# Relational graph message passing with hyperbolic mixing over block-sorted edges

A Trainium2 kernel in raw Bass, and a series of changes to it. Each change is traced through the code, then its result is given.

Preparation sorts 200000 edges by node block: the DVE builds one-hots, the PE ranks them in PSUM, and Pool scatters four-word records into `payload`. SP loads the records back in 52 groups of 32 tiles, and `types` turns relation ids into rows: the DVE compares, the PE transposes and multiplies, ACT copies, and SP stores `rel_rows`. The passes then run over the groups: Pool gathers rows, the PE fetches head rows through transposed one-hots, the DVE and ACT form messages, and `sum_group` adds them by block in PSUM, from where the DVE adds them into `acc`. Halves `h` of `pay`, `rows` and `onehot` alternate between groups. Counting semaphores with computed thresholds order the engines, and `meet` joins all five between phases.

## The inputs

The reference program's inputs, by name, type and shape:

~~~text
x: float32 [12500, 64]
src: int32 [200000]
dst: int32 [200000]
edge_type_33: int32 [200000]
edge_weight1: float32 [200000, 1]
L0_gnn_relation_emb: float32 [32, 64]
L1_gnn_msg_W: float32 [2, 64, 129]
L1_gnn_msg_b: float32 [2, 64]
L1_gnn_gru_Wih: float32 [2, 192, 64]
L1_gnn_gru_bih: float32 [2, 192]
L1_gnn_gru_Whh: float32 [2, 192, 64]
L1_gnn_gru_bhh: float32 [2, 192]
L2_gnn_W1_l: float32 [64, 16]
L2_gnn_b1: float32 [16]
L2_gnn_W1_r: float32 [64, 16]
L2_gnn_W2_l: float32 [16, 64]
L2_gnn_b2: float32 [64]
L2_gnn_W2_r: float32 [16, 64]
L3_gnn_W1_l: float32 [128, 64]
L3_gnn_b1: float32 [128]
L3_gnn_W1_r: float32 [128, 64]
L3_gnn_W2_l: float32 [64, 128]
L3_gnn_b2: float32 [64]
L3_gnn_W2_r: float32 [64, 128]
~~~

## The kernel

This version passes the check below. Parts that the changes do not touch are left out, as marked.

~~~python
import concourse.bass as bass
from concourse import mybir
from contextlib import ExitStack
FP32 = mybir.dt.float32
BF16 = mybir.dt.bfloat16
I32 = mybir.dt.int32
I16 = mybir.dt.int16
ALU = mybir.AluOpType
ACT = mybir.ActivationFunctionType
AX = mybir.AxisListType
P = 128
D = 64
N = 12500
NB = -(-N // P)
LAST = N - (NB - 1) * P
E = 200000
EP, EC = 125, E // 125
R = 32
G = 32
QG = G // 4
HG = G // 2
ANSWERS = 6
MIXES = 3
GROUPS = 52
TILES = GROUPS * G
assert TILES >= E // P + NB and GROUPS % 2 == 0
ITERS = GROUPS // 2
W = D + 2
TW = 100
C_EE, C_NE, C_A, C_PP = 96, 97, 98, 99
RW = D + 2
CH = 5
HC = 40
NCH = HC // CH
GITERS = EC // HC // 2
KB = 7
NITERS = NB // KB
assert NITERS * KB == NB
MIN_NORM = 1e-15
MAX_NORM = 1.0 - 0.004
ARTANH_MAX = 1.0 - 1e-7
LN_EPS = 1e-5
PASSES = 8
AHEAD = (2, 2)
SLOTS = 56
def build(nc, a, out):
    ctx = ExitStack()
    with ctx:
        def sb(name, shape, dt=FP32):
            return ctx.enter_context(nc.sbuf_tensor(name, shape, dt))
        def sem(name):
            return ctx.enter_context(nc.semaphore(name))
        payload = [nc.dram_tensor(f"payload_{k}", (TILES * P, 4), I32, kind="Internal").ap() for k in ("src", "dst")]
        block_rows = [nc.dram_tensor(f"block_rows_{k}", (1, TILES), I16, kind="Internal").ap() for k in ("src", "dst")]
        rel_rows = nc.dram_tensor("rel_rows", (GROUPS, P, G * RW), FP32, kind="Internal").ap()
        table_hyp = nc.dram_tensor("table_hyp", (NB * P, TW), FP32, kind="Internal").ap()
        table_lin = nc.dram_tensor("table_lin", (NB * P, D), FP32, kind="Internal").ap()
        x_room = sb("xs", [P, NB + 1, D])
        xs = x_room[:, 0:NB, :]
        acc = sb("acc", [P, NB + HG - 1, D])
        tab = sb("tab", [P, NB, TW])
        rows = sb("rows", [P, 2, G, TW])
        onehot = sb("onehot", [P, 2, G, P])
        head0 = sb("head0", [P, G, TW])
        rel0 = sb("rel0", [P, G, RW])
        msg = sb("msg", [P, G, D])
        type_hot = sb("type_hot", [P, 2, G, R])
        sel_t = sb("sel_t", [P, 2, 4 * P])
        pay = sb("pay", [P, 2, G, 4], I32)
        sc = sb("sc", [P, SLOTS, G])
        blocks = sb("blocks", [1, TILES], I16)
# ... lines 72 to 113 left out
        TPP = TILES // P
# ... lines 115 to 117 left out
        tile_cmp = flat_rows[:, 4900:4900 + TPP * NB].rearrange("p (t b) -> p t b", b=NB)
        flat_msg = msg[:, :, :].rearrange("p a b -> p (a b)")
        fill = flat_msg.bitcast(I32)[:, 0:G * 4].rearrange("p (t k) -> p t k", k=4)
        rel_sq = flat_msg[:, 512:512 + 4 * D].rearrange("p (a b) -> p a b", b=D)
        early = head0[:, :, :].rearrange("p t c -> p (t c)")
        key_early = early.bitcast(I32)[0:EP, 0:EC]
        type_early = early.bitcast(BF16)[0:EP, 2 * EC:3 * EC]
        key_hot = early.bitcast(BF16)[0:EP, 0:HC * P].rearrange("p (c n) -> p c n", n=P)
        none_early = early.bitcast(BF16)[0:EP, 3 * EC:4 * EC]
        hot = flat_hot
        def part(width, at=[0]):
            v = hot[:, at[0]:at[0] + KB * width].rearrange("p (b c) -> p b c", c=width)
            at[0] += KB * width
            return v
        st_us, st_xs = [part(P), part(P)], [part(D + 3), part(D + 3)]
        st_uT, st_xT, st_hT, st_g, st_o = part(P), part(P), part(P), part(256), part(D)
        st_u = st_us[0]
        HB = NB // 2
        sq_early = flat_hot[:, 4000:4000 + HB * D].rearrange("p (b d) -> p b d", d=D)
        q_in = [flat_hot[:, 4000:4000 + KB * P].rearrange("p (b c) -> p b c", c=P), st_u]
        q_turned = [flat_hot[:, 5000:5000 + KB * P].rearrange("p (b c) -> p b c", c=P), st_uT]
        pair = [ctx.enter_context(nc.psum_tensor(f"pair{i}", [P, 1024], FP32)) for i in range(4)]
        bank = [pair[i // 2][:, 512 * (i % 2):512 * (i % 2) + 512] for i in range(8)]
        ps_sel, ps_head = (bank[0], bank[2]), bank[3]
        ps_types, ps_rel = bank[0], (bank[3], bank[0])
        ps_iota = bank[1][:, 0:P]
        ps_mix = bank[1][:, P:2 * P].rearrange("p (k t) -> p k t", k=4)
        ps_weight = bank[0][:, 0:NB]
        ps_half = [p[:, :] for p in pair[2:4]]
        ps_sort_iota = bank[2][:, 3 * P:4 * P]
        ps_degree = [bank[7][:, P * k:P * k + NB] for k in range(2)]
        ps_total = [bank[0], bank[3]]
        ps_q = [(bank[4], bank[5], bank[6]), (bank[0], bank[1], bank[2])]
        tick = {k: sem(f"tick_{k}") for k in ("sp", "pool", "dve", "act", "pe")}
        arrived = sem("arrived")
        loads = sem("loads")
        consts_here = sem("consts_here")
        src_here = sem("src_here")
        edges_here = sem("edges_here")
        filled = sem("filled")
        rows_here = sem("rows_here")
        stores = sem("stores")
        cleared = sem("cleared")
        x_again = sem("x_again")
        S = {}
        for k in range(2):
            for n in ("hist_counted", "count_hot", "start_ready", "ranked", "rank_read", "staged", "hot_ready", "key_hot", "degree_read"):
                S[n, k] = sem(f"{n}_{k}")
            S["sent", k] = [sem(f"sent_{k}_{h}") for h in range(2)]
            for n in ("norms_asked", "norms_done", "q_staged", "q_transposed", "q_copied", "q_made", "q_kept"):
                S[n, k] = sem(f"{n}_{k}")
        loaded = [sem(f"loaded_{h}") for h in range(2)]
        rel_moved = [sem(f"rel_moved_{h}") for h in range(2)]
        types_made, types_turned, types_kept, rel_made, rel_kept = (
            sem(x) for x in ("types_made", "types_turned", "types_kept", "rel_made", "rel_kept"))
        hot_made, rows_free, accumulated, scattered = (sem(x) for x in ("hot_made", "rows_free", "accumulated", "scattered"))
        LOADED, HOT, FREE, ADDED, SUMMED = ITERS * 16, GROUPS * 2, GROUPS + 2, GROUPS * 2 + 2, GROUPS * 2
        for n in range(PASSES):
            S["gathered", n] = [sem(f"gathered_{n}_{h}") for h in range(2)]
            if n < 2:
                for m in ("transposed", "sel_copied", "fetched", "fetch_copied", "asked", "answered", "coefficients", "mixed"):
                    S[m, n] = sem(f"{m}_{n}")
        for n in range(3):
            for m in ("blk_staged", "blk_transposed", "blk_copied", "blk_mid", "blk_mid_kept", "blk_made", "blk_act", "blk_act2", "blk_back"):
                S[m, n + 10] = sem(f"{m}_{n}")
        block = ctx.enter_context(nc.Block())
        EPB = 5
        def over(v, w):
            return v.unsqueeze(2).to_broadcast([v.shape[0], v.shape[1], w])
        def meet(eng, k):
            eng.drain().then_inc(arrived, 1)
            eng.wait_ge(arrived, EPB * k)
        def await_reg(eng, who, s, v):
            eng.wait_ge(s, v)
            eng.sem_inc(tick[who], 1)
        def half(u):
            return slice(HG * u, HG * u + HG)
        pv = [p.rearrange("(g q t) k -> g q t k", q=P, t=G) for p in payload]
        b_next = 1
        BN = {}
# ... lines 198 to 202 left out
        def run(n):
            q = [next(slot) for _ in range(n)][0]
            return sc[:, q:q + n, :]
        NN, YY, Q4, RN, T1, T2, BB, CC, CN, NR, DN, RD = (run(n) for n in (2, 2, 4, 2, 2, 2, 2, 4, 2, 2, 2, 2))
        PA, PB, MS, EW, EO, SQ, RS = (run(n) for n in (2, 2, 2, 4, 4, 2, 2))
        OM, KC, XY, DD, DC, U1, U2, U3, A1, B1 = (run(1)[:, 0, :] for _ in range(10))
        @block.sync
        def _(sp):
# ... lines 211 to 217 left out
            with sp.Fori(0, GROUPS) as g:
                for k in range(2):
                    sp.dma_start(pv[k][bass.ds(g, 1)].rearrange("a q t k -> (a q) t k"), fill).then_inc(filled, 16)
            sp.wait_ge(cleared, 2)
            sp.dma_start(relT[:, :], a["relT"]).then_inc(loads, 16)
# ... lines 223 to 232 left out
            def load_rowoff(k):
                sp.dma_start(blocks[0:1, :], block_rows[k]).then_inc(rows_here, 16)
                sp.wait_ge(rows_here, 16 * (k + 1))
            def load_pay(k, i, h):
                sp.dma_start(pay[:, h, :, :],
                             pv[k][bass.ds(2 * i + h, 1)].rearrange("a q t k -> (a q) t k")).then_inc(loaded[h], 16)
            def load_rel(i, h):
                sp.dma_start(rel[h].rearrange("p t c -> p (t c)"),
                             rel_rows[bass.ds(2 * i + h, 1)].rearrange("a q c -> (a q) c")).then_inc(rel_moved[h], 16)
            def store_rel(i, h):
                await_reg(sp, "sp", rel_kept, 2 * QG * i + (QG * h + QG))
                sp.dma_start(rel_rows[bass.ds(2 * i + h, 1)].rearrange("a q c -> (a q) c"),
                             rel[h].rearrange("p t c -> p (t c)")).then_inc(rel_moved[h], 16)
            def types_pair(i, free):
                for h in range(2):
                    if free:
                        await_reg(sp, "sp", types_made, 2 * i + (h - 1))
                    load_pay(0, i, h)
                for h in range(2):
                    store_rel(i, h)
            def run_pass(m, k):
                if m < 2:
                    for h in range(2):
                        sp.wait_ge(rows_free, m * FREE + h + 1)
                        load_pay(k, 0, h)
                        load_rel(0, h)
                with sp.Fori(1 if m < 2 else 0, ITERS) as i:
                    for h in range(2):
                        await_reg(sp, "sp", rows_free, 2 * i + (m * FREE + h + 1))
                        load_pay(k, i, h)
                        if m < 2:
                            await_reg(sp, "sp", S["mixed", m], MIXES * 2 * i + MIXES * (h - 1))
                            load_rel(i, h)
                sp.wait_ge(loaded[1], (m + 2) * LOADED)
                sp.wait_ge(loaded[0], (m + 2) * LOADED)
                meet(sp, BN[f"pass{m}"])
            def store_table(dst, srcv):
                nonlocal stored
                sp.dma_start(dst.rearrange("(b p) c -> p b c", p=P), srcv).then_inc(stores, 16)
                stored += 16
                sp.wait_ge(stores, stored)
            load_rowoff(0)
            for h in range(2):
                sp.wait_ge(S["sent", 0][h], GITERS * HC * 16)
            types_pair(0, False)
            with sp.Fori(1, NITERS + 2) as i:
                types_pair(i, True)
            sp.wait_ge(S["q_kept", 0], NITERS)
            store_table(table_hyp, tab[:, :, :])
            with sp.Fori(NITERS + 2, ITERS) as i:
                types_pair(i, True)
            for h in range(2):
                sp.wait_ge(rel_moved[h], LOADED)
            meet(sp, BN["prep0"])
            run_pass(0, 0)
            sp.wait_ge(S["q_kept", 1], NITERS)
            store_table(table_hyp, tab[:, :, :])
            meet(sp, BN["hop0"])
            run_pass(1, 0)
            sp.wait_ge(cleared, 3)
            sp.dma_start(xs[:, 0:NB - 1, :], a["x"][0:(NB - 1) * P, :].rearrange("(b p) d -> p b d", p=P)).then_inc(x_again, 16)
            sp.dma_start(xs[0:LAST, NB - 1, :], a["x"][(NB - 1) * P:N, :]).then_inc(x_again, 16)
            for t in range(2):
                sp.dma_start(w_cnt[D + 1:D + 2, t, :], a["L1_gnn_msg_b"][t:t + 1, :]).then_inc(x_again, 16)
                sp.dma_start(w_cnt[D + 2:D + 3, t, :], a["msg_WT"][t, 2 * D:2 * D + 1, :]).then_inc(x_again, 16)
                sp.dma_start(w_msg[:, t, :], a["msg_WT"][t, 0:2 * D, :]).then_inc(x_again, 16)
# ... lines 299 to 341 left out
        def _(pool):
            pool.wait_ge(filled, 2 * GROUPS * 16)
            for k in range(2):
                sent = S["sent", k]
                with pool.Fori(0, GITERS) as i:
                    for h in range(2):
                        await_reg(pool, "pool", S["staged", k], 2 * i + (h + 1))
                        for c in range(HC):
                            pool.indirect_dma_start(
                                out=payload[k][:, :], out_offset=bass.IndirectOffsetOnAxis(ap=addr[:, h, c:c + 1], axis=0),
                                in_=stage[:, h, c, :], in_offset=None,
                                bounds_check=TILES * P - 1, oob_is_err=False).then_inc(sent[h], 16)
            for k in range(2):
                for h in range(2):
                    pool.wait_ge(S["sent", k][h], GITERS * HC * 16)
            meet(pool, BN["prep0"])
            def gather(m, i, h):
                table, width = (table_hyp, TW) if m < 2 else (table_lin, D)
                await_reg(pool, "pool", loaded[h], 16 * i + ((m + 1) * LOADED + 16))
                await_reg(pool, "pool", rows_free, 2 * i + (m * FREE + h + 1))
                for t in range(G):
                    pool.indirect_dma_start(
                        out=rows[:, h, t, 0:width], out_offset=None, in_=table[:, :],
                        in_offset=bass.IndirectOffsetOnAxis(ap=pay[:, h, t, 0:1], axis=0)).then_inc(S["gathered", m][h], 16)
            def mix(m, g, h):
                hd, rl = head[h][:, :, 0:D], rel[h][:, :, 0:D]
                await_reg(pool, "pool", S["coefficients", m], MIXES * g + 1)
                nc.gpsimd.tensor_tensor(rl, rl, over(EO[:, 3, :], D), ALU.mult).then_inc(S["mixed", m], 1)
                await_reg(pool, "pool", S["mixed", m], MIXES * g + 1)
                for u in range(2):
                    await_reg(pool, "pool", S["coefficients", m], MIXES * g + (u + 2))
                    nc.gpsimd.tensor_tensor(hd[:, half(u), :], hd[:, half(u), :], rl[:, half(u), :], ALU.add).then_inc(S["mixed", m], 1)
            def run_pass(m):
                if m < 2:
                    gather(m, 0, 0)
                    gather(m, 0, 1)
                    with pool.Fori(0, ITERS - 1) as i:
                        for h in range(2):
                            mix(m, 2 * i + h, h)
                            gather(m, i + 1, h)
                    mix(m, GROUPS - 2, 0)
                    mix(m, GROUPS - 1, 1)
                else:
                    with pool.Fori(0, ITERS) as i:
                        for h in range(2):
                            gather(m, i, h)
                for h in range(2):
                    pool.wait_ge(S["gathered", m][h], ITERS * G * 16)
                meet(pool, BN[f"pass{m}"])
# ... lines 391 to 405 left out
        def _(pe):
# ... lines 407 to 413 left out
            def place_from_start(k):
                pe.wait_ge(S["start_ready", k], 1)
                nc.tensor.matmul(place[0:EP, 0:CH * NB], ident[:, 0:EP], start_f.rearrange("p c b -> p (c b)"),
                                 start=True, stop=False, skip_group_check=True)
            def rank(k, i, h):
                await_reg(pe, "pe", S["hot_ready", k], 2 * i + (h + 1))
                for c in range(NCH):
                    hot_c = hist[:, h, c * CH:c * CH + CH, :].rearrange("p c b -> p (c b)")
                    nc.tensor.matmul(place[0:EP, 0:CH * NB], before[0:EP, 0:EP], hot_c,
                                     start=False, stop=False, skip_group_check=True).then_inc(S["ranked", k], 1)
                    await_reg(pe, "pe", S["rank_read", k], (2 * i + h) * NCH + (c + 1))
                    nc.tensor.matmul(place[0:EP, 0:CH * NB], notbefore[0:EP, 0:EP], hot_c,
                                     start=False, stop=False, skip_group_check=True)
            def degrees(k, i, h, first):
                await_reg(pe, "pe", S["key_hot", k], 2 * i + (h + 1))
                for c in range(HC):
                    last = nc.tensor.matmul(ps_degree[k], key_hot[:, c, :], hist[:, h, c, :],
                                            start=first and c == 0, stop=False, skip_group_check=True)
                last.then_inc(S["degree_read", k], 1)
            def q_step(k, i):
                one, two, made = ps_q[k]
                await_reg(pe, "pe", S["q_staged", k], i + 1)
                for j in range(KB):
                    last = nc.tensor.transpose((one, two)[j // 4][0:D, (j % 4) * P:(j % 4) * P + P], q_in[k][:, j, 0:D], ident[:, :])
                last.then_inc(S["q_transposed", k], 1)
                await_reg(pe, "pe", S["q_copied", k], i + 1)
                for j in range(KB):
                    last = nc.tensor.matmul(made[:, j * R:j * R + R], q_turned[k][0:D, j, :], relT[:, :], start=True, stop=True)
                last.then_inc(S["q_made", k], 1)
            def make_q(k):
                with pe.Fori(0, NITERS) as i:
                    q_step(k, i)
            def types(i, h, first=False):
                await_reg(pe, "pe", types_made, 2 * i + (h + 1))
                if not first:
                    await_reg(pe, "pe", rel_kept, 2 * QG * i + QG * h)
                for c in range(2):
                    if c:
                        await_reg(pe, "pe", types_kept, 4 * i + (2 * h + 1))
                    for j in range(4):
                        q = 4 * c + j
                        last = nc.tensor.transpose(ps_types[:, j * P:j * P + P],
                                                   type_hot[:, h, 4 * q:4 * q + 4, :].rearrange("p a b -> p (a b)"), ident[:, :])
                    last.then_inc(types_turned, 1)
                await_reg(pe, "pe", types_kept, 4 * i + (2 * h + 2))
                for q in range(QG):
                    if q > 1:
                        await_reg(pe, "pe", rel_kept, 2 * QG * i + (QG * h + q - 1))
                    nc.tensor.matmul(ps_rel[q % 2][:, 0:4 * RW], type_t[:, q, :], relblk[:, :, :].rearrange("p a b -> p (a b)"),
                                     start=True, stop=True).then_inc(rel_made, 1)
            for h in range(2):
                pe.wait_ge(S["count_hot", 0], h + 1)
                count(0, hist, h, h == 0)
            with pe.Fori(0, GITERS - 1) as i:
                for h in range(2):
                    await_reg(pe, "pe", S["count_hot", 0], 2 * i + (h + 3))
                    count(0, hist, h, False)
            place_from_start(0)
            for h in range(2):
# ... lines 473 to 476 left out
            with pe.Fori(1, GITERS) as i:
                for h in range(2):
                    rank(0, i, h)
                    degrees(0, i, h, False)
                    await_reg(pe, "pe", S["count_hot", 1], 2 * i + (h + 1))
                    count(1, later, h, False)
            place_from_start(1)
            for h in range(2):
# ... lines 485 to 487 left out
            for i in range(2):
                for h in range(2):
                    types(i, h, i + h == 0)
            with pe.Fori(1, NITERS + 1) as i:
                for h in range(2):
                    rank(1, i, h)
                    degrees(1, i, h, False)
                    types(i + 1, h)
                q_step(0, i - 1)
            with pe.Fori(NITERS + 1, GITERS) as i:
                for h in range(2):
                    rank(1, i, h)
                    degrees(1, i, h, False)
                    for j in range(2):
                        types(2 * i + (h - NITERS), j)
            regs = [pe.alloc_register(f"head_block_{j}") for j in range(4)]
            sum_regs = [pe.alloc_register(f"sum_block_{j}") for j in range(HG)]
            def turn(m, g, h, q):
                if q % (QG // 2) == 0:
                    await_reg(pe, "pe", hot_made, 2 * g + (m * HOT + q // (QG // 2) + 1))
                if q > 1:
                    await_reg(pe, "pe", S["sel_copied", m], g * QG + (q - 1))
                for j in range(4):
                    last = nc.tensor.transpose(ps_sel[q % 2][:, j * P:j * P + P], onehot[:, h, 4 * q + j, :], ident[:, :])
                last.then_inc(S["transposed", m], 1)
            def fetch(m, g, h, q):
                await_reg(pe, "pe", S["fetch_copied", m], g * QG + (q + 2))
                await_reg(pe, "pe", S["sel_copied", m], g * QG + (q + 1))
                for j in range(4):
                    b = pe.snap(regs[j], min_val=0, max_val=NB - 1)
                    last = nc.tensor.matmul(ps_head[:, j * TW:j * TW + TW], sel_t[:, q % 2, j * P:j * P + P],
                                            flat_tab[:, bass.ds(b * TW, TW)], start=True, stop=True)
                last.then_inc(S["fetched", m], 1)
            def fetch_group(m, g, h):
                turn(m, g, h, 0)
                turn(m, g, h, 1)
                for q in range(QG):
                    pe.load(regs, blocks[0:1, bass.ds(g * G + 4 * q, 4)])
                    fetch(m, g, h, q)
                    if q + 2 < QG:
                        turn(m, g, h, q + 2)
            def sum_group(m, g, h):
                hyp = m < 2
                for u in range(2):
                    sums = ps_half[u]
                    pe.load(sum_regs, blocks[0:1, bass.ds(g * G + HG * u, HG)])
                    first = pe.snap(sum_regs[0], min_val=0, max_val=NB - 1)
                    await_reg(pe, "pe", accumulated, 2 * g + (m * ADDED + u + 1))
# ... lines 536 to 541 left out
                    for j in range(HG):
# ... lines 543 to 549 left out
                        if m == 2:
                            nc.tensor.matmul(ps_weight[:, bass.ds(block_, 1)], onehot[:, h, t, :], rows[:, h, t, D:D + 1],
                                             start=False, stop=False, skip_group_check=True)
                    last.then_inc(scattered, 1)
            def run_pass(m):
                if m < 2:
                    fetch_group(m, 0, 0)
                    with pe.Fori(0, ITERS - 1) as i:
                        fetch_group(m, 2 * i + 1, 1)
                        sum_group(m, 2 * i, 0)
                        fetch_group(m, 2 * i + 2, 0)
                        sum_group(m, 2 * i + 1, 1)
                    fetch_group(m, GROUPS - 1, 1)
                    sum_group(m, GROUPS - 2, 0)
                    sum_group(m, GROUPS - 1, 1)
                else:
                    if m == 2:
                        nc.tensor.matmul(ps_weight, zeros_bf[0:1, :], ones_bf[0:1, 0:NB], start=True, stop=False, skip_group_check=True)
                    with pe.Fori(0, ITERS) as i:
                        for h in range(2):
                            await_reg(pe, "pe", hot_made, 4 * i + (m * HOT + 2 * h + 2))
                            await_reg(pe, "pe", S["gathered", m][h], (i + 1) * (G * 16))
                            sum_group(m, 2 * i + h, h)
                meet(pe, BN[f"pass{m}"])
# ... lines 574 to 643 left out
        def _(act):
# ... lines 645 to 651 left out
            def q_step(k, i):
                one, two, _ = ps_q[k]
                await_reg(act, "act", S["q_transposed", k], i + 1)
                nc.scalar.copy(q_turned[k][0:D, 0:4, :], one[0:D, :].rearrange("p (b c) -> p b c", c=P))
                nc.scalar.copy(q_turned[k][0:D, 4:KB, :], two[0:D, 0:(KB - 4) * P].rearrange("p (b c) -> p b c", c=P)
                               ).then_inc(S["q_copied", k], 1)
            def make_q(k):
                with act.Fori(0, NITERS) as i:
                    q_step(k, i)
            def types(i, h, stored=True):
                for c in range(2):
                    await_reg(act, "act", types_turned, 4 * i + (2 * h + c + 1))
                    nc.scalar.copy(type_t[:, 4 * c:4 * c + 4, :], ps_types[:, :].rearrange("p (q e) -> p q e", e=P)
                                   ).then_inc(types_kept, 1)
                if stored:
                    await_reg(act, "act", rel_moved[h], 16 * i)
                for q in range(QG):
                    await_reg(act, "act", rel_made, 2 * QG * i + (QG * h + q + 1))
                    nc.scalar.copy(rel[h][:, 4 * q:4 * q + 4, :].rearrange("p a b -> p (a b)"),
                                   ps_rel[q % 2][:, 0:4 * RW]).then_inc(rel_kept, 1)
            def run_pass(m):
                if m >= 2:
                    meet(act, BN[f"pass{m}"])
                    return
                act.sem_inc(S["fetch_copied", m], 2)
                def steps(g, h):
                    def copy_sel(q):
                        await_reg(act, "act", S["transposed", m], g * QG + (q + 1))
                        nc.scalar.copy(sel_t[:, q % 2, :], ps_sel[q % 2][:, :]).then_inc(S["sel_copied", m], 1)
                    def copy_fetch(q):
                        await_reg(act, "act", S["fetched", m], g * QG + (q + 1))
                        nc.scalar.copy(head[h][:, 4 * q:4 * q + 4, :].rearrange("p a b -> p (a b)"),
                                       ps_head[:, 0:4 * TW]).then_inc(S["fetch_copied", m], 1)
                    copy_sel(0)
                    copy_sel(1)
                    for q in range(QG):
                        copy_fetch(q)
                        if q + 2 < QG:
                            copy_sel(q + 2)
                        yield
                def answer(g, h, n, o, iv, f):
                    await_reg(act, "act", S["asked", m], 4 * g + n)
                    nc.scalar.activation(o, iv, f).then_inc(S["answered", m], 1)
                def group(g, h, ahead):
                    answer(g, h, 1, T1, T1, ACT.Tanh)
                    for _ in range(AHEAD[0]):
                        next(ahead, None)
                    answer(g, h, 2, U1, U2, ACT.Sqrt)
                    for _ in range(AHEAD[1]):
                        next(ahead, None)
                    answer(g, h, 3, SQ, SQ, ACT.Sqrt)
                    answer(g, h, 4, A1, A1, ACT.Ln)
                    for _ in ahead:
                        pass
                    for u in range(2):
                        res = head[h][:, half(u), 0:D]
                        await_reg(act, "act", S["mixed", m], MIXES * g + (u + 2))
                        nc.scalar.activation(res, res, ACT.Relu).then_inc(S["answered", m], 1)
                for _ in steps(0, 0):
                    pass
                with act.Fori(0, ITERS - 1) as i:
                    group(2 * i, 0, steps(2 * i + 1, 1))
                    group(2 * i + 1, 1, steps(2 * i + 2, 0))
                group(GROUPS - 2, 0, steps(GROUPS - 1, 1))
                group(GROUPS - 1, 1, iter(()))
                meet(act, BN[f"pass{m}"])
            def root(k, c):
                act.wait_ge(S["norms_asked", k], c)
                nc.scalar.activation(stat[:, 1, :], stat[:, 0, :], ACT.Sqrt).then_inc(S["norms_done", k], 1)
# ... lines 721 to 752 left out
                def turned(step):
                    await_reg(act, "act", S["blk_transposed", s], step + 1)
                    copy_turned(s, True)
# ... lines 756 to 805 left out
        def _(dve):
            V = nc.vector
            def tt(o, x, y_, op, last=True):
                r = V.tensor_tensor(o, x, y_, op)
                if last:
                    dve.drain()
                return r
# ... lines 813 to 818 left out
            def stt(o, x, c, y_, o1, o2):
                V.scalar_tensor_tensor(out=o, in0=x, scalar=c, in1=y_, op0=o1, op1=o2)
                dve.drain()
            def recip(o, x):
                V.reciprocal(o, x)
                dve.drain()
            def rsum(o, x):
                V.reduce_sum(o, x, axis=AX.X)
                dve.drain()
# ... lines 828 to 851 left out
            def make_hist(k, hot_, h, c0):
                V.tensor_tensor(hot_[:, h, :, :], over(keyf[k][:, bass.ds(c0, HC)], NB),
                                ps_sort_iota[0:EP, 0:NB].unsqueeze(1).to_broadcast([EP, HC, NB]), ALU.is_equal)
            def make_key(k):
                V.tensor_scalar(key_early, edges_in[:, k, :], 7, None, ALU.arith_shift_right)
                dve.drain()
                V.tensor_copy(keyf[k], key_early)
                dve.drain()
# ... lines 860 to 883 left out
            def rank(k, i, h):
                c0 = i * (2 * HC) + h * HC
                make_hist(k, hist, h, c0)
                dve.drain().then_inc(S["hot_ready", k], 1)
                await_reg(dve, "dve", S["sent", k][h], i * (HC * 16))
                V.tensor_copy(stage[0:EP, h, :, 0], edges_in[:, 1 - k, bass.ds(c0, HC)])
                V.tensor_scalar(stage[0:EP, h, :, 1], edges_in[:, k, bass.ds(c0, HC)], P - 1, None, ALU.bitwise_and)
                V.tensor_copy(stage[0:EP, h, :, 2], edges_in[:, 2, bass.ds(c0, HC)])
                V.tensor_copy(stage[0:EP, h, :, 3].bitcast(FP32), edges_in[:, 3, bass.ds(c0, HC)].bitcast(FP32))
                dve.drain()
                for c in range(NCH):
                    await_reg(dve, "dve", S["ranked", k], (2 * i + h) * NCH + (c + 1))
                    V.tensor_tensor(picked, bank[1][0:EP, 0:CH * NB].rearrange("p (c b) -> p c b", b=NB),
                                    hist[:, h, c * CH:c * CH + CH, :], ALU.mult).then_inc(S["rank_read", k], 1)
                    dve.drain()
                    rsum(posf[:, c * CH:c * CH + CH], picked)
                V.tensor_copy(posi[:, 0, :], posf)
                dve.drain()
                V.tensor_scalar(posi[:, 1, :], posi[:, 0, :], P - 1, 5, ALU.bitwise_and, ALU.logical_shift_left)
                V.tensor_scalar(posi[:, 2, :], posi[:, 0, :], 7, G - 1, ALU.arith_shift_right, ALU.bitwise_and)
                V.tensor_scalar(posi[:, 3, :], posi[:, 0, :], -(P * G), None, ALU.bitwise_and)
                dve.drain()
                V.tensor_tensor(posi[:, 1, :], posi[:, 1, :], posi[:, 2, :], ALU.bitwise_or)
                dve.drain()
                V.tensor_tensor(addr[0:EP, h, :], posi[:, 1, :], posi[:, 3, :], ALU.bitwise_or)
                dve.drain().then_inc(S["staged", k], 1)
                await_reg(dve, "dve", S["degree_read", k], 2 * i + h)
                V.tensor_tensor(key_hot, over(stage[0:EP, h, :, 1], P),
                                ps_sort_iota[0:EP, :].unsqueeze(1).to_broadcast([EP, HC, P]), ALU.is_equal)
                dve.drain().then_inc(S["key_hot", k], 1)
# ... lines 914 to 942 left out
            def squares(v, o):
                tt(big, v, v, ALU.mult)
                rsum(o, big)
            def squares_early(v, o):
                for b in range(0, NB, HB):
                    tt(sq_early, v[:, b:b + HB, :], v[:, b:b + HB, :], ALU.mult)
                    rsum(o[:, b:b + HB], sq_early)
# ... lines 950 to 963 left out
            def q_step(k, i):
                V.tensor_copy(q_in[k][:, :, 0:D], tab[:, bass.ds(i * KB, KB), 0:D])
                dve.drain().then_inc(S["q_staged", k], 1)
                await_reg(dve, "dve", S["q_made", k], i + 1)
                V.tensor_copy(tab[:, bass.ds(i * KB, KB), D:D + R], ps_q[k][2][:, 0:KB * R].rearrange("p (b c) -> p b c", c=R))
                dve.drain().then_inc(S["q_kept", k], 1)
            def make_q(k):
                with dve.Fori(0, NITERS) as i:
                    q_step(k, i)
            def types(i, h, turned=True):
                await_reg(dve, "dve", loaded[h], 16 * i + 16)
                if turned:
                    await_reg(dve, "dve", types_turned, 4 * i + 2 * (h - 1))
                V.tensor_tensor(type_hot[:, h, :, :], over(pay[:, h, :, 2], R),
                                ps_sort_iota[:, 1:R + 1].unsqueeze(1).to_broadcast([P, G, R]), ALU.is_equal)
                dve.drain().then_inc(types_made, 1)
            for h in range(2):
                dve.wait_ge(S["sent", 0][h], GITERS * HC * 16)
                rank(1, 0, h)
            dve.wait_ge(loads, 7 * 16)
            tt(rel_sq, relblk[:, :, 0:D], relblk[:, :, 0:D], ALU.mult)
            rsum(relblk[:, :, D], rel_sq)
            prepare(0, squares_early)
            for i in range(2):
                for h in range(2):
                    types(i, h, i > 0)
            with dve.Fori(1, NITERS + 1) as i:
                for h in range(2):
                    rank(1, i, h)
                    types(i + 1, h)
                q_step(0, i - 1)
            with dve.Fori(NITERS + 1, GITERS) as i:
                for h in range(2):
                    rank(1, i, h)
                    for j in range(2):
                        types(2 * i + (h - NITERS), j)
            for k in range(2):
                dve.wait_ge(S["degree_read", k], 2 * GITERS)
            V.tensor_copy(degree[:, :, 0], ps_degree[0])
            V.tensor_copy(stat[:, 5, :], ps_degree[1])
            reg = dve.alloc_register("sum_block")
            flat_acc = acc[:, :, :].rearrange("p a b -> p (a b)")
            def ask(m):
                dve.drain().then_inc(S["asked", m], 1)
            def answered(m, g, n):
                await_reg(dve, "dve", S["answered", m], ANSWERS * g + n)
            def both(v):
                return v.unsqueeze(1).to_broadcast([P, 2, G])
            def four(v):
                return v.unsqueeze(1).to_broadcast([P, 4, G])
            def messages(m, g, h, between, meanwhile):
                t_, hd, rl, hot_ = rows[:, h, :, :], head[h], rel[h], type_hot[:, h, :, :]
# ... lines 1016 to 1018 left out
                MUL, ADD, SUB, MAX = ALU.mult, ALU.add, ALU.subtract, ALU.max
                SH, HY, RT = Q4[:, 0:2, :], Q4[:, 1:3, :], Q4[:, 2:4, :]
# ... lines 1021 to 1024 left out
                def ttl(o, x, y_, op):
                    TT(o, x, y_, op)
                    level()
# ... lines 1028 to 1168 left out
                TT(ps_mix[:, 1, :], EO[:, 1, :], U2, ADD)
                dve.drain().then_inc(S["coefficients", m], 1)
                for u in range(2):
                    th, tr = hd[:, half(u), 0:D], t_[:, half(u), 0:D]
                    TT(th, th, over(ps_mix[:, 0, half(u)], D), MUL)
                    TT(tr, tr, over(ps_mix[:, 1, half(u)], D), MUL)
                    level()
                    TT(th, th, tr, ADD)
                    dve.drain().then_inc(S["coefficients", m], 1)
                dve.sem_inc(rows_free, 1)
            def make_half_hot(m, i, h, u):
                if u == 0:
                    await_reg(dve, "dve", loaded[h], 16 * i + ((m + 1) * LOADED + 16))
                t = half(u)
                V.tensor_tensor(onehot[:, h, t, :], over(pay[:, h, t, 1], P),
                                ps_iota.unsqueeze(1).to_broadcast([P, HG, P]), ALU.is_equal)
                V.tensor_tensor(type_hot[:, h, t, :], over(pay[:, h, t, 2], R),
                                ps_iota[:, 1:R + 1].unsqueeze(1).to_broadcast([P, HG, R]), ALU.is_equal)
                dve.drain().then_inc(hot_made, 1)
            def make_hot(m, i, h):
                await_reg(dve, "dve", loaded[h], 16 * i + ((m + 1) * LOADED + 16))
                V.tensor_tensor(onehot[:, h, :, :], over(pay[:, h, :, 1], P),
                                ps_iota.unsqueeze(1).to_broadcast([P, G, P]), ALU.is_equal)
                if m == 2:
                    V.tensor_copy(rows[:, h, :, D], pay[:, h, :, 3].bitcast(FP32))
                dve.drain().then_inc(hot_made, 2)
            def sum_made(m, g, u):
                await_reg(dve, "dve", scattered, 2 * g + (m * SUMMED + u + 1))
            def add_half(m, g, u):
                dve.load(reg, blocks[0:1, bass.ds(g * G + HG * u, 1)])
                at = bass.ds(dve.snap(reg, min_val=0, max_val=NB - 1) * D, HG * D)
                V.tensor_tensor(flat_acc[:, at], flat_acc[:, at], ps_half[u], ALU.add)
                dve.drain().then_inc(accumulated, 1)
            def add_sums(m, g):
                for u in range(2):
                    sum_made(m, g, u)
                    add_half(m, g, u)
            def hyp_group(m, i, h, between, meanwhile):
                await_reg(dve, "dve", S["gathered", m][h], (i + 1) * (G * 16))
                await_reg(dve, "dve", S["fetch_copied", m], (2 * i + h) * QG + (QG + 2))
                await_reg(dve, "dve", rel_moved[h], 16 * i + ((m + 1) * LOADED + 16))
                messages(m, 2 * i + h, h, between, meanwhile)
            def run_pass(m):
                V.tensor_copy(ps_iota, iota[:, :])
                V.memset(acc[:, :, :], 0.0)
                dve.drain()
                dve.sem_inc(rows_free, 2)
                dve.sem_inc(accumulated, 2)
                if m < 2:
                    def turnover(i, h, u):
                        sum_made(m, 2 * i + h, u)
                        make_half_hot(m, i + 1, h, u)
                        add_half(m, 2 * i + h, u)
                    def add_only(g, u):
                        sum_made(m, g, u)
                        add_half(m, g, u)
                    for u in range(2):
                        make_half_hot(m, 0, 0, u)
                    hyp_group(m, 0, 0, lambda: make_half_hot(m, 0, 1, 0), lambda: make_half_hot(m, 0, 1, 1))
                    with dve.Fori(0, ITERS - 1) as i:
                        hyp_group(m, i, 1, lambda: turnover(i, 0, 0), lambda: turnover(i, 0, 1))
                        hyp_group(m, i + 1, 0, lambda: turnover(i, 1, 0), lambda: turnover(i, 1, 1))
                    hyp_group(m, ITERS - 1, 1, lambda: add_only(GROUPS - 2, 0), lambda: add_only(GROUPS - 2, 1))
                    add_sums(m, GROUPS - 1)
                else:
                    with dve.Fori(0, ITERS) as i:
                        for h in range(2):
                            make_hot(m, i, h)
                            await_reg(dve, "dve", S["gathered", m][h], (i + 1) * (G * 16))
                            add_sums(m, 2 * i + h)
                            dve.sem_inc(rows_free, 1)
                meet(dve, BN[f"pass{m}"])
# ... lines 1241 to 1358 left out
def kernel(**inputs):
# ... lines 1360 to 1374 left out
    x["iota"] = _np.tile(_np.arange(P, dtype=_np.float32), (P, 1))
# ... lines 1376 to 1378 left out
    for name, v in x.items():
        v = _np.ascontiguousarray(v)
        arrays[f"in_{name}"] = v
        aps[name] = nc.dram_tensor(f"in_{name}", v.shape, _mybir.dt.from_np(v.dtype), kind="ExternalInput").ap()
    out = nc.dram_tensor("out_0", (N, D), _mybir.dt.float32, kind="ExternalOutput").ap()
# ... lines 1384 to 1387 left out
~~~

## The check

Each version is built for the chip and then run in the instruction-level simulator with its race detector on. The run must end, and the outputs must be finite and agree with the reference within bounds. A version can fail by a data race (a PSUM bank conflict among them), a semaphore race, a deadlock, NaN or inf, wrong values, a read of memory that it has not written, or a refusal by the build. The simulator fills memory that was never written with NaN and refuses most reads of bytes that still belong to an earlier tile.

## Change 1, to the kernel above

~~~diff
--- before.py
+++ after.py
@@ -444,7 +444,7 @@
                 with pe.Fori(0, NITERS) as i:
                     q_step(k, i)
             def types(i, h, first=False):
-                await_reg(pe, "pe", types_made, 2 * i + (h + 1))
+                await_reg(pe, "pe", types_made, 6 * i + (3 * h + 1))
                 if not first:
                     await_reg(pe, "pe", rel_kept, 2 * QG * i + QG * h)
                 for c in range(2):
~~~

The PE's `types` now waits for `types_made` to reach `6 * i + (3 * h + 1)` instead of `2 * i + (h + 1)` before it transposes `type_hot`. Two things are to be checked: whether the increments of `types_made` by the DVE's `types` reach every value the PE waits for, and whether SP's wait on `types_made` in `types_pair` counts by the same scale.

The DVE's `types` ends in `dve.drain().then_inc(types_made, 1)`, one increment per call. It is called 4 times ahead of the loops, 14 × 2 times in `dve.Fori(1, NITERS + 1)` and 5 × 4 times after that, 52 in all, while the PE's call for `i` = 25, `h` = 1 now asks for 154. The shortage is met much earlier. The PE's `types(0, 0)` asks for 1 and runs; `types(0, 1)` asks for 4. The DVE's first two calls give 2, and its third, `types(1, 0)`, first awaits `loaded[0]` at 32.

SP's `2 * i + (h - 1)` still counts one per call, as the DVE does; for `i` = 1, `h` = 0 it needs 1, already posted. SP does not get that far, because `store_rel(0, 1)` stands before it and awaits `rel_kept` at 16. ACT has added 8; its next eight lie behind `types_turned` at 3, and the PE has posted 2. PE waits for DVE, DVE for SP's second load, SP for ACT, ACT for PE. All stand still.

Verdict: it deadlocks.

Result: the version deadlocked.

~~~text
DeadlockException: Deadlock detected!
simulate(): machine quiescent with 5 timeline(s) still parked — deadlock:
  Core 0: SP waits for ACT, ACT waits for PE, PE waits for DVE, DVE waits for SP.
  The program has branches, so an instruction said to be still to come may never run.
  Core 0: SP is stuck at I-95 (EventSemaphore, just before kernel.py:244): rel_kept (Sem159) is 8 and must be >= 16. ACT I-17102 (TensorCopy, kernel.py:670) would add 1, but comes 5 instructions after I-17095, where ACT is stuck; 71 more instructions would add to it.
  Core 0: ACT is stuck at I-17095 (EventSemaphore, just before kernel.py:664): types_turned (Sem156) is 2 and must be >= 3. PE I-4064 (Matmult, kernel.py:455) would add 1, but comes 5 instructions after I-4058, where PE is stuck; 17 more instructions would add to it.
[cut]
~~~

## Change 2, to the kernel above

~~~diff
--- before.py
+++ after.py
@@ -53,6 +53,7 @@
         payload = [nc.dram_tensor(f"payload_{k}", (TILES * P, 4), I32, kind="Internal").ap() for k in ("src", "dst")]
         block_rows = [nc.dram_tensor(f"block_rows_{k}", (1, TILES), I16, kind="Internal").ap() for k in ("src", "dst")]
         rel_rows = nc.dram_tensor("rel_rows", (GROUPS, P, G * RW), FP32, kind="Internal").ap()
+        head_hots = nc.dram_tensor("head_hots", (2 * GROUPS, P, HG * P), FP32, kind="Internal").ap()
         table_hyp = nc.dram_tensor("table_hyp", (NB * P, TW), FP32, kind="Internal").ap()
         table_lin = nc.dram_tensor("table_lin", (NB * P, D), FP32, kind="Internal").ap()
         x_room = sb("xs", [P, NB + 1, D])
@@ -132,6 +133,7 @@
         st_us, st_xs = [part(P), part(P)], [part(D + 3), part(D + 3)]
         st_uT, st_xT, st_hT, st_g, st_o = part(P), part(P), part(P), part(256), part(D)
         st_u = st_us[0]
+        hot_half = [flat_msg[:, 0:HG * P], flat_hot[:, 5900:5900 + HG * P]]
         HB = NB // 2
         sq_early = flat_hot[:, 4000:4000 + HB * D].rearrange("p (b d) -> p b d", d=D)
         q_in = [flat_hot[:, 4000:4000 + KB * P].rearrange("p (b c) -> p b c", c=P), st_u]
@@ -168,6 +170,7 @@
                 S[n, k] = sem(f"{n}_{k}")
         loaded = [sem(f"loaded_{h}") for h in range(2)]
         rel_moved = [sem(f"rel_moved_{h}") for h in range(2)]
+        hot_moved = [sem(f"hot_moved_{u}") for u in range(2)]
         types_made, types_turned, types_kept, rel_made, rel_kept = (
             sem(x) for x in ("types_made", "types_turned", "types_kept", "rel_made", "rel_kept"))
         hot_made, rows_free, accumulated, scattered = (sem(x) for x in ("hot_made", "rows_free", "accumulated", "scattered"))
@@ -243,11 +246,22 @@
                 await_reg(sp, "sp", rel_kept, 2 * QG * i + (QG * h + QG))
                 sp.dma_start(rel_rows[bass.ds(2 * i + h, 1)].rearrange("a q c -> (a q) c"),
                              rel[h].rearrange("p t c -> p (t c)")).then_inc(rel_moved[h], 16)
+            def store_hot(i, h, u):
+                await_reg(sp, "sp", types_made, 6 * i + (3 * h + u + 2))
+                sp.dma_start(head_hots[bass.ds(4 * i + (2 * h + u), 1)].rearrange("a q c -> (a q) c"), hot_half[u]).then_inc(hot_moved[u], 16)
+            def load_hot(m, i, h, u, free):
+                if free:
+                    await_reg(sp, "sp", scattered, 4 * i + (m * SUMMED + 2 * h + u - 3))
+                sp.dma_start(onehot[:, h, half(u), :].rearrange("p t n -> p (t n)"),
+                             head_hots[bass.ds(4 * i + (2 * h + u), 1)].rearrange("a q c -> (a q) c")).then_inc(hot_moved[u], 16)
             def types_pair(i, free):
                 for h in range(2):
                     if free:
-                        await_reg(sp, "sp", types_made, 2 * i + (h - 1))
+                        await_reg(sp, "sp", types_made, 6 * i + 3 * (h - 1))
                     load_pay(0, i, h)
+                for h in range(2):
+                    for u in range(2):
+                        store_hot(i, h, u)
                 for h in range(2):
                     store_rel(i, h)
             def run_pass(m, k):
@@ -256,6 +270,8 @@
                         sp.wait_ge(rows_free, m * FREE + h + 1)
                         load_pay(k, 0, h)
                         load_rel(0, h)
+                        for u in range(2):
+                            load_hot(m, 0, h, u, False)
                 with sp.Fori(1 if m < 2 else 0, ITERS) as i:
                     for h in range(2):
                         await_reg(sp, "sp", rows_free, 2 * i + (m * FREE + h + 1))
@@ -263,6 +279,8 @@
                         if m < 2:
                             await_reg(sp, "sp", S["mixed", m], MIXES * 2 * i + MIXES * (h - 1))
                             load_rel(i, h)
+                            for u in range(2):
+                                load_hot(m, i, h, u, True)
                 sp.wait_ge(loaded[1], (m + 2) * LOADED)
                 sp.wait_ge(loaded[0], (m + 2) * LOADED)
                 meet(sp, BN[f"pass{m}"])
@@ -283,6 +301,7 @@
                 types_pair(i, True)
             for h in range(2):
                 sp.wait_ge(rel_moved[h], LOADED)
+                sp.wait_ge(hot_moved[h], GROUPS * 16)
             meet(sp, BN["prep0"])
             run_pass(0, 0)
             sp.wait_ge(S["q_kept", 1], NITERS)
@@ -444,7 +463,7 @@
                 with pe.Fori(0, NITERS) as i:
                     q_step(k, i)
             def types(i, h, first=False):
-                await_reg(pe, "pe", types_made, 2 * i + (h + 1))
+                await_reg(pe, "pe", types_made, 6 * i + (3 * h + 1))
                 if not first:
                     await_reg(pe, "pe", rel_kept, 2 * QG * i + QG * h)
                 for c in range(2):
@@ -504,7 +523,7 @@
             sum_regs = [pe.alloc_register(f"sum_block_{j}") for j in range(HG)]
             def turn(m, g, h, q):
                 if q % (QG // 2) == 0:
-                    await_reg(pe, "pe", hot_made, 2 * g + (m * HOT + q // (QG // 2) + 1))
+                    await_reg(pe, "pe", hot_moved[q // (QG // 2)], 16 * g + ((m + 1) * GROUPS * 16 + 16))
                 if q > 1:
                     await_reg(pe, "pe", S["sel_copied", m], g * QG + (q - 1))
                 for j in range(4):
@@ -977,6 +996,11 @@
                 V.tensor_tensor(type_hot[:, h, :, :], over(pay[:, h, :, 2], R),
                                 ps_sort_iota[:, 1:R + 1].unsqueeze(1).to_broadcast([P, G, R]), ALU.is_equal)
                 dve.drain().then_inc(types_made, 1)
+                for u in range(2):
+                    await_reg(dve, "dve", hot_moved[u], 32 * i + 16 * h)
+                    V.tensor_tensor(hot_half[u].rearrange("p (t n) -> p t n", n=P), over(pay[:, h, half(u), 1], P),
+                                    ps_sort_iota.unsqueeze(1).to_broadcast([P, HG, P]), ALU.is_equal)
+                    dve.drain().then_inc(types_made, 1)
             for h in range(2):
                 dve.wait_ge(S["sent", 0][h], GITERS * HC * 16)
                 rank(1, 0, h)
@@ -1180,8 +1204,6 @@
                 if u == 0:
                     await_reg(dve, "dve", loaded[h], 16 * i + ((m + 1) * LOADED + 16))
                 t = half(u)
-                V.tensor_tensor(onehot[:, h, t, :], over(pay[:, h, t, 1], P),
-                                ps_iota.unsqueeze(1).to_broadcast([P, HG, P]), ALU.is_equal)
                 V.tensor_tensor(type_hot[:, h, t, :], over(pay[:, h, t, 2], R),
                                 ps_iota[:, 1:R + 1].unsqueeze(1).to_broadcast([P, HG, R]), ALU.is_equal)
                 dve.drain().then_inc(hot_made, 1)
~~~

The source one-hots are built in the DVE's `types`, stored to `head_hots`, and reloaded into `onehot` by `load_hot`, with `turn` waiting on `hot_moved`. Two things are to be checked: whether both `hot_half` buffers share no bytes with live data during preparation, and whether `turn`'s wait on `hot_moved[u]` implies that its own group's load landed while the other `h`'s load may be in flight.

`hot_half[0]` is all 2048 columns of `flat_msg`. Pool passes `pool.wait_ge(filled, 2 * GROUPS * 16)` after `fill` is read, and `rel_sq` is finished by drained DVE instructions ahead of `types`. `hot_half[1]` starts at column 5900; `q_in[0]` ends at 4896, `q_turned[0]` at 5896, and `sq_early` serves `prepare(0, squares_early)` before the first `types`. Each rewrite awaits `32 * i + 16 * h`, every earlier store of that half. Among the printed views this place holds.

The stores bring each `hot_moved[u]` to 52 × 16 = 832, which SP awaits. In pass 0 the `h` = 0 load takes `hot_moved[0]` to 848 and the `h` = 1 load to 864. The only wait between them is on `rows_free`, which `dve.sem_inc(rows_free, 2)` satisfies for both, so both can be in flight together. `turn` for group 0 awaits 832 + 16 = 848. The Trainium skill, "DMA: Bandwidth & Descriptors", states that each DMA posts its 16 piecewise and that two in flight on one semaphore fill each other's count. The wait can pass on the other load's increments: a semaphore race, with `onehot` not fully landed.

Verdict: it fails with a semaphore race.

Result: the version failed with a semaphore race.

~~~text
SemaphoreRace: PE (I-5142) waits for semaphore $155 hot_moved_0 >= 848, which can be met by SP (I-307) (incremented it to 848) and also by SP (I-312) (incremented it to 864): on hardware the wait may pass after either.
~~~

## Change 3, to the kernel above

~~~diff
--- before.py
+++ after.py
@@ -53,6 +53,7 @@
         payload = [nc.dram_tensor(f"payload_{k}", (TILES * P, 4), I32, kind="Internal").ap() for k in ("src", "dst")]
         block_rows = [nc.dram_tensor(f"block_rows_{k}", (1, TILES), I16, kind="Internal").ap() for k in ("src", "dst")]
         rel_rows = nc.dram_tensor("rel_rows", (GROUPS, P, G * RW), FP32, kind="Internal").ap()
+        head_hots = nc.dram_tensor("head_hots", (2 * GROUPS, P, HG * P), FP32, kind="Internal").ap()
         table_hyp = nc.dram_tensor("table_hyp", (NB * P, TW), FP32, kind="Internal").ap()
         table_lin = nc.dram_tensor("table_lin", (NB * P, D), FP32, kind="Internal").ap()
         x_room = sb("xs", [P, NB + 1, D])
@@ -132,6 +133,7 @@
         st_us, st_xs = [part(P), part(P)], [part(D + 3), part(D + 3)]
         st_uT, st_xT, st_hT, st_g, st_o = part(P), part(P), part(P), part(256), part(D)
         st_u = st_us[0]
+        hot_half = [flat_msg[:, 0:HG * P], flat_hot[:, 5900:5900 + HG * P]]
         HB = NB // 2
         sq_early = flat_hot[:, 4000:4000 + HB * D].rearrange("p (b d) -> p b d", d=D)
         q_in = [flat_hot[:, 4000:4000 + KB * P].rearrange("p (b c) -> p b c", c=P), st_u]
@@ -168,6 +170,7 @@
                 S[n, k] = sem(f"{n}_{k}")
         loaded = [sem(f"loaded_{h}") for h in range(2)]
         rel_moved = [sem(f"rel_moved_{h}") for h in range(2)]
+        hot_moved = [sem(f"hot_moved_{u}") for u in range(2)]
         types_made, types_turned, types_kept, rel_made, rel_kept = (
             sem(x) for x in ("types_made", "types_turned", "types_kept", "rel_made", "rel_kept"))
         hot_made, rows_free, accumulated, scattered = (sem(x) for x in ("hot_made", "rows_free", "accumulated", "scattered"))
@@ -243,11 +246,22 @@
                 await_reg(sp, "sp", rel_kept, 2 * QG * i + (QG * h + QG))
                 sp.dma_start(rel_rows[bass.ds(2 * i + h, 1)].rearrange("a q c -> (a q) c"),
                              rel[h].rearrange("p t c -> p (t c)")).then_inc(rel_moved[h], 16)
+            def store_hot(i, h, u):
+                await_reg(sp, "sp", types_made, 6 * i + (3 * h + u + 2))
+                sp.dma_start(head_hots[bass.ds(4 * i + (2 * h + u), 1)].rearrange("a q c -> (a q) c"), hot_half[u]).then_inc(hot_moved[u], 16)
+            def load_hot(m, i, h, u, free):
+                if free:
+                    await_reg(sp, "sp", scattered, 4 * i + (m * SUMMED + 2 * h + u - 3))
+                sp.dma_start(onehot[:, h, half(u), :].rearrange("p t n -> p (t n)"),
+                             head_hots[bass.ds(4 * i + (2 * h + u), 1)].rearrange("a q c -> (a q) c")).then_inc(hot_moved[u], 16)
             def types_pair(i, free):
                 for h in range(2):
                     if free:
-                        await_reg(sp, "sp", types_made, 2 * i + (h - 1))
+                        await_reg(sp, "sp", types_made, 6 * i + 3 * (h - 1))
                     load_pay(0, i, h)
+                for h in range(2):
+                    for u in range(2):
+                        store_hot(i, h, u)
                 for h in range(2):
                     store_rel(i, h)
             def run_pass(m, k):
@@ -256,6 +270,8 @@
                         sp.wait_ge(rows_free, m * FREE + h + 1)
                         load_pay(k, 0, h)
                         load_rel(0, h)
+                        for u in range(2):
+                            load_hot(m, 0, h, u, False)
                 with sp.Fori(1 if m < 2 else 0, ITERS) as i:
                     for h in range(2):
                         await_reg(sp, "sp", rows_free, 2 * i + (m * FREE + h + 1))
@@ -263,6 +279,8 @@
                         if m < 2:
                             await_reg(sp, "sp", S["mixed", m], MIXES * 2 * i + MIXES * (h - 1))
                             load_rel(i, h)
+                            for u in range(2):
+                                load_hot(m, i, h, u, True)
                 sp.wait_ge(loaded[1], (m + 2) * LOADED)
                 sp.wait_ge(loaded[0], (m + 2) * LOADED)
                 meet(sp, BN[f"pass{m}"])
@@ -283,6 +301,7 @@
                 types_pair(i, True)
             for h in range(2):
                 sp.wait_ge(rel_moved[h], LOADED)
+                sp.wait_ge(hot_moved[h], GROUPS * 16)
             meet(sp, BN["prep0"])
             run_pass(0, 0)
             sp.wait_ge(S["q_kept", 1], NITERS)
@@ -444,7 +463,7 @@
                 with pe.Fori(0, NITERS) as i:
                     q_step(k, i)
             def types(i, h, first=False):
-                await_reg(pe, "pe", types_made, 2 * i + (h + 1))
+                await_reg(pe, "pe", types_made, 6 * i + (3 * h + 1))
                 if not first:
                     await_reg(pe, "pe", rel_kept, 2 * QG * i + QG * h)
                 for c in range(2):
@@ -977,6 +996,11 @@
                 V.tensor_tensor(type_hot[:, h, :, :], over(pay[:, h, :, 2], R),
                                 ps_sort_iota[:, 1:R + 1].unsqueeze(1).to_broadcast([P, G, R]), ALU.is_equal)
                 dve.drain().then_inc(types_made, 1)
+                for u in range(2):
+                    await_reg(dve, "dve", hot_moved[u], 32 * i + 16 * h)
+                    V.tensor_tensor(hot_half[u].rearrange("p (t n) -> p t n", n=P), over(pay[:, h, half(u), 1], P),
+                                    ps_sort_iota.unsqueeze(1).to_broadcast([P, HG, P]), ALU.is_equal)
+                    dve.drain().then_inc(types_made, 1)
             for h in range(2):
                 dve.wait_ge(S["sent", 0][h], GITERS * HC * 16)
                 rank(1, 0, h)
@@ -1180,8 +1204,6 @@
                 if u == 0:
                     await_reg(dve, "dve", loaded[h], 16 * i + ((m + 1) * LOADED + 16))
                 t = half(u)
-                V.tensor_tensor(onehot[:, h, t, :], over(pay[:, h, t, 1], P),
-                                ps_iota.unsqueeze(1).to_broadcast([P, HG, P]), ALU.is_equal)
                 V.tensor_tensor(type_hot[:, h, t, :], over(pay[:, h, t, 2], R),
                                 ps_iota[:, 1:R + 1].unsqueeze(1).to_broadcast([P, HG, R]), ALU.is_equal)
                 dve.drain().then_inc(hot_made, 1)
~~~

The source one-hots are built in the DVE's `types`, stored to `head_hots` and reloaded into `onehot` by `load_hot`, while `turn` keeps its wait on `hot_made`. Two things are to be checked: whether `load_hot` overwrites a half of `onehot` only after `sum_group` has finished with it, and whether `turn`'s wait on `hot_made` orders its transposes after the load of that half.

For a reused half SP awaits `scattered` at `4 * i + (m * SUMMED + 2 * h + u - 3)`. `sum_group` adds one per half, on its last matmul, so half `u` of group `2 * (i - 1) + h` is increment 4i + 2h + u − 3 of its pass, and a pass adds 104 = `SUMMED`. The PE runs a group's `turn` ahead of its `sum_group`, and matmuls complete in program order. The overwrite comes after both readers; this place holds.

`turn` for group 0 awaits `hot_made` at 1. `make_half_hot` posts it after `loaded[0]` reaches 432, the `pay` load alone, and now writes only `type_hot`. The load of `onehot[:, 0, 0:16, :]` raises `hot_moved[0]`, which the PE nowhere awaits. SP issues that 1 MiB behind 64 KiB of `pay` and 1.03 MiB of `rel`, so the PE can transpose `onehot[:, 0, 0:4, :]` into `ps_sel[0]` before it lands. The printed preparation views of `flat_hot` start at column 4000 and the sorting covers `EP` = 125 partitions, so no printed line fills those 512 columns on all 128 partitions. Never-written NaN reaches bank 0.

Verdict: it produces NaN or inf.

Result: the version produced NaN or inf.

~~~text
NonfiniteError: pair0 has 1536 nan elements, 2.34375%
~~~

## Change 4, to the kernel above

~~~diff
--- before.py
+++ after.py
@@ -995,8 +995,6 @@
             with dve.Fori(NITERS + 1, GITERS) as i:
                 for h in range(2):
                     rank(1, i, h)
-                    for j in range(2):
-                        types(2 * i + (h - NITERS), j)
             for k in range(2):
                 dve.wait_ge(S["degree_read", k], 2 * GITERS)
             V.tensor_copy(degree[:, :, 0], ps_degree[0])
@@ -1178,7 +1176,7 @@
                 dve.sem_inc(rows_free, 1)
             def make_half_hot(m, i, h, u):
                 if u == 0:
-                    await_reg(dve, "dve", loaded[h], 16 * i + ((m + 1) * LOADED + 16))
+                    await_reg(dve, "dve", loaded[h], 16 * i + (m * LOADED + 16))
                 t = half(u)
                 V.tensor_tensor(onehot[:, h, t, :], over(pay[:, h, t, 1], P),
                                 ps_iota.unsqueeze(1).to_broadcast([P, HG, P]), ALU.is_equal)
@@ -1186,7 +1184,7 @@
                                 ps_iota[:, 1:R + 1].unsqueeze(1).to_broadcast([P, HG, R]), ALU.is_equal)
                 dve.drain().then_inc(hot_made, 1)
             def make_hot(m, i, h):
-                await_reg(dve, "dve", loaded[h], 16 * i + ((m + 1) * LOADED + 16))
+                await_reg(dve, "dve", loaded[h], 16 * i + (m * LOADED + 16))
                 V.tensor_tensor(onehot[:, h, :, :], over(pay[:, h, :, 1], P),
                                 ps_iota.unsqueeze(1).to_broadcast([P, G, P]), ALU.is_equal)
                 if m == 2:
@@ -1206,7 +1204,6 @@
             def hyp_group(m, i, h, between, meanwhile):
                 await_reg(dve, "dve", S["gathered", m][h], (i + 1) * (G * 16))
                 await_reg(dve, "dve", S["fetch_copied", m], (2 * i + h) * QG + (QG + 2))
-                await_reg(dve, "dve", rel_moved[h], 16 * i + ((m + 1) * LOADED + 16))
                 messages(m, 2 * i + h, h, between, meanwhile)
             def run_pass(m):
                 V.tensor_copy(ps_iota, iota[:, :])
~~~

The change removes the `types` calls from the DVE's last preparation loop, lowers the `loaded` thresholds in `make_half_hot` and `make_hot` by one `LOADED`, and drops `hyp_group`'s wait on `rel_moved`. Two things are to be checked: whether `types_made` reaches every value that the PE and SP await, and whether `pay` and `rel` hold the current group's data when the DVE reads them.

The DVE's `types` adds one to `types_made` per call. The calls left are 4 ahead of the loops and 14 × 2 in `dve.Fori(1, NITERS + 1)`, 32 in all. The PE's last preparation loop still calls `types(2 * i + (h - NITERS), j)`; at `i` = 15 the first is `types(16, 0)`, which awaits 33. Nothing is left to post it. The DVE enters `rank(1, 15, 1)` and awaits `ranked` at 31 × 8 + 1 = 249, but the PE has posted 248 and stands before its next `rank`. SP's own waits for pair 16 are 31 and 32, both met; then `store_rel(16, 0)` needs `rel_kept` at 264, and ACT stops at 256 because `types_turned` stays at 64 of 65. Pool lacks `staged` 32. Preparation is deadlocked.

In pass 0 the lowered threshold is `16 * i + 16`, while preparation loads alone are to bring `loaded[h]` to 26 × 16 = 416, so it would not hold the DVE behind the pass's `pay` load, and no `rel_moved` wait guards `rel` in `hyp_group`. That second fault, a data race, lies in the passes, which the parked DVE never enters.

Verdict: it deadlocks.

Result: the version deadlocked.

~~~text
DeadlockException: Deadlock detected!
simulate(): machine quiescent with 5 timeline(s) still parked — deadlock:
  The program has branches, so an instruction said to be still to come may never run.
  Core 0: PE is stuck at I-4612 (EventSemaphore, just before kernel.py:455): types_made (Sem155) is 32 and must be >= 33. Everything found on this core that adds to it has run; DVE I-19598 (Drain, just before kernel.py:965) is the last in program order.
  Core 0: PL is stuck at I-975 (EventSemaphore, just before kernel.py:350): staged_1 (Sem138) is 31 and must be >= 32. DVE I-19746 (Drain, just before kernel.py:911) adds 1 on each pass of its loop, and DVE is stuck in that loop at I-19797; 1 more instruction would add to it.
[cut]
~~~
